# A change to a kernel

A Trainium2 kernel in raw Bass. Each change is traced through the code before it is run; then its result is given, and at the end why.

## The inputs

From the reference program:

~~~python
kernel_name = 'mk_seq_postln_d2_jaxref_r8_4bdee6'
~~~

The reference program's inputs, by name, type and shape:

~~~text
L0_attn_x: float32 [8, 256, 256]
L0_attn_Wq: float32 [16, 128, 256]
L0_attn_Wk: float32 [16, 128, 256]
L0_attn_Wv: float32 [16, 128, 256]
L0_ffn_router_w: float32 [256, 16]
L0_ffn_router_b: float32 [16]
L0_ffn_expert_w: float32 [256, 256]
L0_ffn_expert_b: float32 [256]
L1_attn_W: float32 [512, 256]
L1_attn_b: float32 [512]
L1_ffn_rms_weight: float32 [256]
L1_ffn_router_w: float32 [256, 8]
L1_ffn_w_gate: float32 [8, 256, 128]
L1_ffn_w_up: float32 [8, 256, 128]
L1_ffn_w_down: float32 [8, 128, 256]
L1_ffn_sw_gate: float32 [256, 128]
L1_ffn_sw_up: float32 [256, 128]
L1_ffn_sw_down: float32 [128, 256]
~~~

## The kernel

This version passes the check below. Parts that the changes do not touch are left out, as marked.

~~~python
import struct
from contextlib import ExitStack
import concourse.bass as bass
from concourse import mybir
F32 = mybir.dt.float32
BF16 = mybir.dt.bfloat16
I32 = mybir.dt.int32
F32R = mybir.dt.float32r
ACT = mybir.ActivationFunctionType
ALU = mybir.AluOpType
AX = mybir.AxisListType
P = 128
NB, T, C = 8, 256, 256
TT = T // P
NT = NB * TT
HC = 128
NH, HD = 16, 8
PAIRS = NH // 2
SLOTS = 6
KS = SLOTS * HD
# ... lines 21 to 35 left out
RUNS = (((0, 2), (0, 3), (0, 1)), ((0, 3), (0, 1), (0, 2)))
SPREAD = (SLOTS + 1, SLOTS)
KB = 3
# ... lines 39 to 41 left out
SCALE = float(HD) ** -0.5
LN_EPS = 1e-5
E0 = 16
TOP = NB * T // E0
# ... lines 46 to 49 left out
N_LATER = 12
# ... lines 51 to 61 left out
def program(nc, x_in, Wq, Wk, Wv, r0_w, r0_b, e0_w, e0_b, W1, b1, rms_w, r1_w, w_gate, w_up, w_down,
            sw_gate, sw_up, sw_down, out):
    with ExitStack() as whole:
# ... lines 65 to 68 left out
        m.xT = keep("xT", [P, 2, NB * T])
# ... lines 70 to 73 left out
        m.before = keep("before", [P, NB, E0], BF16)
        m.ones = keep("ones", [P, P])
        m.e0w = keep("e0w", [P, 2, C])
        m.e0b = keep("e0b", [P, C])
        m.e0b_3 = keep("e0b_3", [P, C], BF16)
        m.share = keep("share", [P, P], BF16)
        m.gain = keep("gain", [P, ROUNDS + 1, 3])
        m.fan = keep("fan", [P, 4])
        m.fans = keep("fans", [P, ROUNDS + 1, 4])
        m.first = keep("first", [P, 2, 4])
        m.short = keep("short", [P, 3], BF16)
        m.w1_nat = keep("w1_nat", [P, 4, C])
        m.b1 = keep("b1s", [P, 4])
        m.rms = keep("rms", [P, 2])
        m.r1w = keep("r1w", [P, 2, E1])
        with nc.sbuf_tensor("w", [P, 3, E1 + 1, 2, FF], F32) as m.w:
            attention(nc, m, x_in, Wq, Wk, Wv, r0_w, r0_b, e0_w, e0_b, W1, b1, rms_w, r1_w, w_gate, w_up, w_down,
                      sw_gate, sw_up, sw_down)
        rest_of_layers(nc, m, out)
class Kept:
    pass
def quantum(r):
    return 2.0 ** (BITS - LOW - 2 - 2 * r)
def attention(nc, m, x_in, Wq, Wk, Wv, r0_w, r0_b, e0_w, e0_b, W1, b1, rms_w, r1_w, w_gate, w_up, w_down,
              sw_gate, sw_up, sw_down):
    pieces_d = nc.dram_tensor("pieces", (2, 2, SLOTS + 1, 2, HD, PAIRS * T), BF16).ap()
    with ExitStack() as ctx:
        x, xT, sg, ident, half_neg = m.x, m.xT, m.sg, m.ident, m.half_neg
        def sb(name, shape, dt=F32):
            return ctx.enter_context(nc.sbuf_tensor(name, shape, dt))
        def psum(name, shape, dt=F32):
            return ctx.enter_context(nc.psum_tensor(name, shape, dt))
        def sem(name):
            return ctx.enter_context(nc.semaphore(name))
        def at_least(eng, s, n):
            if n > 0:
                eng.wait_ge(s, n)
        w_nat = sb("w_nat", [P, 3, P])
        wT = sb("wT", [P, 3 * P])
        ident_b = sb("ident_b", [P, P], BF16)
        causal = sb("causal", [P, 4, P], BF16)
        in_T = sb("in_T", [P, 2, T])
        rest = sb("rest", [P, 2, T])
        piece = sb("piece", [P, 2, 3, 2, T], BF16)
        kT = sb("kT", [P, KB, PAIRS, T], BF16)
        qT = sb("qT", [P, KB, 2, PAIRS, T], BF16)
        vaug = sb("vaug", [P, VB, TT, NH, VW])
        mx = sb("mx", [P, TT, 2, PAIRS])
        nmr = sb("nmr", [P, TT, 2, PAIRS])
        nm = sb("nm", [P, TT, 2, 3, PAIRS], BF16)
        nmT = sb("nmT", [2 * 3 * PAIRS, T], BF16)
        probs = sb("probs", [P, 2, 6, 512])
        oT = sb("oT", [P, 2, 2, 2, T])
        rden = sb("rden", [P, NH])
        attn = sb("attn", [P, TT, 2, PAIRS, HD])
        bst = sb("bst", [P, TT, 6])
        mv = sb("mv", [P, TT, 2])
        rstd = sb("rstd", [P, TT])
        shift = sb("shift", [P, TT])
        rb0 = sb("rb0", [P, E0])
        r0w = sb("r0w", [P, 2, E0])
        lg = sb("lg", [P, TT, E0])
        lgm = sb("lgm", [P, TT])
        e0b_hi = sb("e0b_hi", [P, C], BF16)
        e0b_mid = sb("e0b_mid", [P, C], BF16)
        e0b_low = sb("e0b_low", [P, C], BF16)
        e0b_rest = sb("e0b_rest", [P, C])
        misc = [psum(f"misc{i}", [P, 512]) for i in range(2)]
        abank = [psum(f"abank{i}", [P, 512]) for i in range(2)]
        bbank = [psum(f"bbank{i}", [P, 512]) for i in range(3)]
        obank = psum("obank", [P, 512])
        ld_w, ld_r = sem("ld_w"), sem("ld_r")
        ld_x = [sem(f"ld_x{b}") for b in range(NB)]
        consts = sem("consts")
        wT_ps, wT_sb = sem("wT_ps"), sem("wT_sb")
        inT_ps, inT_sb = sem("inT_ps"), sem("inT_sb")
# ... lines 150 to 156 stand in the diff
        b_ps, b_exp, b_cut, pv_ps, o_sb = sem("b_ps"), sem("b_exp"), sem("b_cut"), sem("pv_ps"), sem("o_sb")
        ot_ps = sem("ot_ps")
        ln_mv, ln_rs, ln_x, ln_last = sem("ln_mv"), sem("ln_rs"), sem("ln_x"), sem("ln_last")
        xT_ps, xT_sb = sem("xT_ps"), sem("xT_sb")
        lg_ps, lg_in, lg_sub, lg_exp, s_tok = sem("lg_ps"), sem("lg_in"), sem("lg_sub"), sem("lg_exp"), sem("s_tok")
# ... lines 162 to 168 stand in the diff
        NMT, QK, V, XT, LG, OT0, OT1, INT = range(MISC)
        ahead = {NMT: -1, QK: 2, V: 1, XT: -3, LG: -3, OT0: -2, OT1: -2, INT: 3}
        emptied = {NMT: (nmT_sb, 1, 1), QK: (part_r, 1, 1), V: (v_sb, 1, 1), XT: (xT_sb, 1, 1), LG: (lg_in, 1, 1),
                   OT0: (o_div, 2, 1), OT1: (o_div, 2, 2), INT: (inT_sb, 1, 1)}
        def in_misc(s, n):
            return uses(s)[n] and not (s >= NB and n in (XT, LG))
        def xt_bank(b):
            return misc[XT % 2] if b < LATE else abank[0]
        def lg_bank(b):
            return misc[LG % 2] if b < LATE else abank[1]
        def last_bank(t):
            return (abank[0], obank)[t]
        def chunk(k):
# ... lines 182 to 187 stand in the diff
            sp.dma_start(x[:, 0:TT, :], x_in[0].rearrange("(n p) c -> p n c", p=P)).then_inc(ld_x[0], 16)
            sp.dma_start(w_nat[:, 0, :], Wq[:, 0:HD, 0:HC]).then_inc(ld_w, 16)
# ... lines 190 to 205 stand in the diff
                    sp.wait_ge(q_zero, 2)
                    sp.wait_ge(k_ones, 2)
                    if b == 0:
# ... lines 209 to 219 stand in the diff
            for i in range(2):
                sp.dma_start(pieces_d[i, 0, SLOTS].rearrange("c d n -> (c d) n"),
                             qT[0:2 * HD, 0, 0, :, :].rearrange("p r t -> p (r t)")).then_inc(zeros, 16)
            write_pieces(0)
            read_rows(0)
# ... lines 225 to 232 stand in the diff
                     (m.rms[:, :], rms_w.rearrange("(k p) -> p k", p=P)),
                     (m.r1w[:, :, :], r1_w.rearrange("(k p) e -> p k e", p=P)),
                     (m.w[:, 0, 0], sw_gate.rearrange("(k p) f -> p k f", p=P)),
                     (m.w[:, 1, 0], sw_up.rearrange("(k p) f -> p k f", p=P)), (m.w[:, 2, 0], sw_down.rearrange("f (k d) -> f k d", k=2)),
# ... lines 237 to 245 stand in the diff
                if b + 2 < NB:
# ... lines 247 to 253 stand in the diff
            pool.memset(ident[:, :], 0.0).then_inc(pool_c, 1)
            pool.memset(ident_b[:, :], 0.0).then_inc(pool_c, 1)
            pool.memset(causal[:, :, :], 0.0).then_inc(pool_c, 1)
            pool.memset(half_neg[:, :], -0.5).then_inc(pool_c, 1)
            pool.wait_ge(pool_c, 4)
            for one in (ident, ident_b):
                pool.affine_select(out=one[:, :], in_=one[:, :], compare_op=ALU.not_equal, fill=1.0, base=0,
                                   pattern=[[-1, P]], channel_multiplier=1).then_inc(consts, 1)
            pool.affine_select(out=causal[:, :, :], in_=causal[:, :, :], compare_op=ALU.is_ge, fill=NEG, base=0,
                               pattern=[[0, 4], [-1, P]], channel_multiplier=1).then_inc(consts, 1)
            beside = vaug[:, :, :, :, HD:].rearrange("p b t h d -> p (b t h) d")
            pool.memset(beside, 0.0).then_inc(v_fixed, 1)
            pool.wait_ge(v_fixed, 1)
            pool.memset(beside[:, :, 0:1], 1.0).then_inc(v_fixed, 1)
            pool.memset(kT[:, :, :, :].rearrange("p b r t -> p (b r t)").bitcast(F32), TWO_ONES).then_inc(k_ones, 1)
            pool.memset(qT[:, 2, :, :, :].rearrange("p a r t -> p (a r t)").bitcast(F32), 0.0).then_inc(k_ones, 1)
            pool.memset(m.ones[:, :], 1.0).then_inc(pool_c, 1)
            pool.memset(m.same[:, 0, :], 0.0).then_inc(masks, 1)
            for c in range(NB):
                pool.wait_ge(masks, c + 1)
                pool.affine_select(out=m.same[:, 0, :], in_=m.same[:, 0, :], compare_op=ALU.not_equal, fill=1.0,
                                   base=-E0 * c, pattern=[[-1, E0]], channel_multiplier=1).then_inc(masks, 1)
            pool.wait_ge(masks, NB + 1)
            pool.tensor_copy(m.same[:, 1:, :], m.same[:, 0:1, :].to_broadcast([P, NB - 1, E0])).then_inc(masks, 1)
            pool.wait_ge(masks, NB + 2)
            pool.affine_select(out=m.before[:, :, :], in_=m.same[:, :, :], compare_op=ALU.is_gt, fill=0.0, base=0,
                               pattern=[[E0, NB], [0, E0]], channel_multiplier=-1).then_inc(masks, 1)
            pool.memset(m.share[:, :], 1.0 / 32).then_inc(tables, 1)
            pool.memset(m.short[:, 0:2], -(TOP - 1) / 8.0).then_inc(tables, 1)
            pool.memset(m.short[:, 2:3], -(NB * T - 2.0 * TOP) / 8.0).then_inc(tables, 1)
            for j in range(4):
                pool.memset(m.fan[:, j:j + 1], float(j)).then_inc(tables, 1)
            pool.memset(m.gain[:, 0, 0:2], quantum(0)).then_inc(tables, 1)
            pool.memset(m.gain[:, 0, 2:3], -quantum(0)).then_inc(tables, 1)
            pool.wait_ge(tables, 9)
            for r in range(ROUNDS + 1):
                pool.tensor_scalar(m.fans[:, r, :], m.fan[:, :], quantum(r), quantum(r - 1) if r > 0 else 0.0, ALU.mult,
                                   ALU.add).then_inc(tables, 1)
                if r > 0:
                    pool.tensor_scalar(m.gain[:, r, :], m.gain[:, 0, :], quantum(r) / quantum(0), None, ALU.mult
                                       ).then_inc(tables, 1)
            for i, unit in enumerate((1.0, 2.0 ** -LOW)):
# ... lines 296 to 302 stand in the diff
                pool.tensor_tensor(e0b_rest[:, :], m.e0b[:, :], e0b_hi[:, :], ALU.subtract).then_inc(bias_ok, 1)
                pool.wait_ge(bias_ok, 3)
                pool.tensor_copy(e0b_mid[:, :], e0b_rest[:, :]).then_inc(bias_ok, 1)
                pool.wait_ge(bias_ok, 4)
                pool.tensor_tensor(e0b_low[:, :], e0b_rest[:, :], e0b_mid[:, :], ALU.subtract).then_inc(bias_ok, 1)
            def cut(b, u, lo, hi):
                pool.wait_ge(b_exp, 12 * b + 6 * u + hi)
                w = P if lo == 0 else T
                part = probs[:, u, lo:hi, :].rearrange("p c (h t) -> p (c h) t", t=w)[:, :, 0:P]
                pool.affine_select(out=part, in_=part, compare_op=ALU.is_ge, fill=0.0, base=0,
                                   pattern=[[0, 8], [1, P]], channel_multiplier=-1).then_inc(b_cut, 1)
            def add_attn(b):
                for t in range(TT):
                    pool.wait_ge(o_div, TT * b + t + 1)
                    xv = x[:, TT * b + t, 0:HC].rearrange("p (r a d) -> p a r d", a=2, d=HD)
                    pool.tensor_tensor(xv, xv, attn[:, t, :, :, :], ALU.add).then_inc(added, 1)
            def scales(b):
                pool.wait_ge(ln_mv, b + 1)
                at_least(pool, ln_x, TT * b)
                pool.tensor_tensor(rstd[:, :], mv[:, :, 1], half_neg[:, 0:TT], ALU.pow).then_inc(ln_rs, 1)
                pool.wait_ge(ln_rs, 2 * b + 1)
# ... lines 324 to 330 stand in the diff
                if prev:
                    cut(s - 2, 1, 2, 6)
                if cur:
                    cut(s - 1, 0, 0, 2)
                    cut(s - 1, 0, 2, 6)
                if prev:
                    add_attn(s - 2)
                if cur:
                    cut(s - 1, 1, 0, 2)
            scales(LATE)
            cut(LATE + 1, 1, 2, 6)
            cut(LATE + 2, 0, 0, 2)
            cut(LATE + 2, 0, 2, 6)
            cut(LATE + 2, 1, 0, 2)
            cut(LATE + 2, 1, 2, 6)
            add_attn(LATE + 1)
            scales(LATE + 1)
            add_attn(LATE + 2)
            scales(LATE + 2)
            pool.wait_ge(tables, N_TABLES)
            pool.wait_ge(bias_ok, 8)
        N_CONST = 3
        @block.scalar
        def _(act):
            for i, w in ((1, Wk), (2, Wv)):
                act.dma_start(w_nat[:, i, :], w[:, 0:HD, 0:HC]).then_inc(ld_w, 16)
            act.dma_start(r0w[:, :, :], r0_w.rearrange("(k p) e -> p k e", p=P)).then_inc(ld_r, 16)
            act.dma_start(rb0[:, :], r0_b.partition_broadcast(P)).then_inc(ld_r, 16)
            def nmT_out(b):
                act.wait_ge(nmT_ps, b + 1)
                for par in range(2):
                    at_least(act, nm_rows[par], 16 * b)
                act.copy(nmT[:, :], misc[NMT % 2][:, :].bitcast(BF16)[0:48, 0:T]).then_inc(nmT_sb, 1)
                act.wait_ge(nmT_sb, b + 1)
                act.dma_start(qT[64 + KS:64 + KM, b % KB, 1, :, :], nmT[24:48, :]).then_inc(nm_rows[1], 16)
            def inT_out(b):
                act.wait_ge(inT_ps, b + 1)
                act.copy(in_T[:, b % 2, :], misc[INT % 2][:, 0:T]).then_inc(inT_sb, 1)
            def v_out(b):
                act.wait_ge(v_ps, b + 1)
                if b == 0:
                    act.wait_ge(v_fixed, 2)
                if b >= VB:
# ... lines 374 to 379 stand in the diff
                act.copy(piece[:, b % 2, 0, :, :], misc[QK % 2][:, :].rearrange("p (a t) -> p a t", a=2)
                         ).then_inc(part_hi, 1)
            def exps(b, k):
                n = 12 * b + k
                u = k // 6
                act.wait_ge(b_ps, n + 1)
                if k % 6 == 0:
                    at_least(act, pv_ps, 2 * b + u - 1)
                act.activation(probs[:, u, k % 6, :], bbank[n % 3][:, :], ACT.Exp, scale=SCALE).then_inc(b_exp, 1)
            def o_out(b, u):
                act.wait_ge(pv_ps, 2 * b + u + 1)
                if u == 0:
                    at_least(act, ot_ps, TT * (b - 1))
                act.copy(oT[:, b % 2, u, :, :], obank[:, :].rearrange("p (a t) -> p a t", a=2)).then_inc(o_sb, 1)
            def xT_out(b):
                act.wait_ge(xT_ps, b + 1)
                act.copy(xT[:, :, b * T:(b + 1) * T],
                         xt_bank(b)[:, :].rearrange("p (k t) -> p k t", k=2)).then_inc(xT_sb, 1)
            def normalise(b):
                act.wait_ge(ln_rs, 2 * b + 2)
                for t in range(TT):
                    xv = x[:, TT * b + t, :]
                    act.activation(xv, xv, ACT.Identity, bias=shift[:, t:t + 1], scale=rstd[:, t:t + 1]
                                   ).then_inc(ln_x, 1)
            def lg_out(b):
                act.wait_ge(lg_sub, b + 1)
                act.activation(sg[:, TT * b:TT * (b + 1), :], lg[:, :, :], ACT.Exp).then_inc(lg_exp, 1)
            def bias_rows():
                act.wait_ge(bias_ok, 5)
                for i, part in enumerate((e0b_hi, e0b_mid, e0b_low)):
                    rows = slice(32 * i, 32 * i + 32)
                    act.copy(m.e0b_3[rows, :], part[rows, :]).then_inc(bias_ok, 1)
            inT_out(0)
            act.wait_ge(wT_ps, 1)
            for i in range(2):
                at = slice(i * P, (i + 1) * P)
                act.copy(wT[:, at].rearrange("p (c d r) -> p r c d", c=2, d=HD),
                         misc[0][:, at].rearrange("p (r c d) -> p r c d", c=2, d=HD)).then_inc(wT_sb, 1)
            act.copy(wT[:, 2 * P:], misc[0][:, 2 * P:3 * P]).then_inc(wT_sb, 1)
            for s in range(-2, NB):
                def has(n):
                    return uses(s)[n]
                for k in range(12):
                    if k == NMT_SLOT and has(NMT):
# ... lines 424 to 435 stand in the diff
                    if k == NORM_SLOT and has(XT):
                        normalise(s - 3)
                    if k == V1_SLOTS[1] and has(OT0):
                        o_out(s - 2, 1)
                    if k == 11 and has(NMT):
                        o_out(s - 1, 0)
                    if k == SOFT_SLOT + 1 and has(LG):
                        lg_out(s - 3)
            nmT_out(LATE + 2)
            for k in range(12 - LAG, 12):
                exps(LATE + 1, k)
            normalise(LATE)
            for k in range(2):
                exps(LATE + 2, k)
            xT_out(LATE)
            for k in range(2, 4):
                exps(LATE + 2, k)
            o_out(LATE + 1, 1)
            for k in range(4, 9):
                exps(LATE + 2, k)
            lg_out(LATE)
            for k in range(9, 12):
                exps(LATE + 2, k)
            o_out(LATE + 2, 0)
            bias_rows()
            o_out(LATE + 2, 1)
            normalise(LATE + 1)
            xT_out(LATE + 1)
            act.wait_ge(ln_rs, 2 * NB)
            xv = x[:, TT * (NB - 1), :]
            act.activation(xv, xv, ACT.Identity, bias=shift[:, 0:1], scale=rstd[:, 0:1]).then_inc(ln_x, 1)
            lg_out(LATE + 1)
            for t in range(TT):
                tile = TT * (NB - 1) + t
                act.wait_ge(xT_ps, NB + t)
                act.copy(xT[:, :, tile * P:(tile + 1) * P],
                         last_bank(t)[:, 0:2 * P].rearrange("p (k t) -> p k t", k=2)).then_inc(xT_sb, 1)
            lg_out(LATE + 2)
        @block.vector
        def _(dve):
            ticks = [0]
            def tick(ins):
                ticks[0] += 1
                ins.then_inc(dve_c, 1)
                return ticks[0]
            for i in range(2):
                dve.memset(qT[:, i, :, :, :].rearrange("p a r t -> p (a r t)").bitcast(F32), 0.0).then_inc(q_zero, 1)
            def maxima(b, k):
                n = 12 * b + k
                u, c, par, pairs = chunk(k)
                t = 0 if c < 2 else 1
                dve.wait_ge(a_ps, n + 1)
                if k == 0:
                    at_least(dve, nm_tok, b)
                dve.tensor_reduce(mx[:, t, par, pairs[0]:pairs[-1] + 1],
                                  abank[n % 2][:, :].rearrange("p (h s) -> p h s", h=len(pairs)), AX.X,
                                  ALU.max).then_inc(a_max, 1)
            def neg_max(b):
                dve.wait_ge(a_max, 12 * (b + 1))
                at_least(dve, nmT_ps, b)
                top = mx[:, :, :, :].rearrange("p t a r -> p (t a) r")
                left = nmr[:, :, :, :].rearrange("p t a r -> p (t a) r")
                part = [nm[:, :, :, i, :].rearrange("p t a r -> p (t a) r") for i in range(3)]
                v = tick(dve.tensor_scalar(part[0], top, -1.0, None, ALU.mult))
                dve.wait_ge(dve_c, v)
                tick(dve.scalar_tensor_tensor(left, top, -1.0, part[0], ALU.mult, ALU.subtract))
                v = tick(dve.scalar_tensor_tensor(part[1], top, -1.0, part[0], ALU.mult, ALU.subtract))
                dve.wait_ge(dve_c, v)
                dve.tensor_tensor(part[2], left, part[1], ALU.subtract).then_inc(nm_tok, 1)
            def left_over(b):
                dve.wait_ge(part_hi, b + 1)
                at_least(dve, part_low, b)
                dve.tensor_tensor(rest[:, :, :], misc[QK % 2][:, :].rearrange("p (a t) -> p a t", a=2),
                                  piece[:, b % 2, 0, :, :], ALU.subtract).then_inc(part_r, 1)
            def middle(b):
                dve.wait_ge(part_r, b + 1)
                dve.tensor_copy(piece[:, b % 2, 1, :, :], rest[:, :, :]).then_inc(part_mid, 1)
            def low(b):
                dve.wait_ge(part_mid, b + 1)
                dve.tensor_tensor(piece[:, b % 2, 2, :, :], rest[:, :, :], piece[:, b % 2, 1, :, :], ALU.subtract
                                  ).then_inc(part_low, 1)
            def residual(b, t):
# ... lines 518 to 520 left out
                at_least(dve, o_div, tile)
                v = tick(dve.reciprocal(rden[:, :], o[:, :, HD]))
                dve.wait_ge(dve_c, v)
                at_least(dve, added, tile - 1)
                dve.tensor_tensor(attn[:, t, :, :, :].rearrange("p a r d -> p (a r) d"), o[:, :, 0:HD],
                                  rden[:, :].unsqueeze(2).to_broadcast([P, NH, HD]), ALU.mult
                                  ).then_inc(o_div, 1)
            def statistics(b):
# ... lines 529 to 531 left out
                at_least(dve, ln_x, TT * b)
                for t in range(TT):
                    dve.wait_ge(dve_c, v)
                    v = tick(dve.bn_aggr(mv[:, t, :], bst[:, t, :]))
                dve.wait_ge(dve_c, v)
                tick(dve.tensor_scalar(mv[:, :, 0], mv[:, :, 0], -1.0, None, ALU.mult))
                dve.tensor_scalar(mv[:, :, 1], mv[:, :, 1], LN_EPS, None, ALU.add).then_inc(ln_mv, 1)
            def softmax_a(b):
                dve.wait_ge(lg_ps, b + 1)
                at_least(dve, lg_exp, b)
                dve.tensor_tensor(lg[:, :, :], lg_bank(b)[:, 0:TT * E0].rearrange("p (t e) -> p t e", e=E0),
                                  rb0[:, :].unsqueeze(1).to_broadcast([P, TT, E0]), ALU.add
                                  ).then_inc(lg_in, 1)
                dve.wait_ge(lg_in, b + 1)
                v = tick(dve.tensor_reduce(lgm[:, :], lg[:, :, :], AX.X, ALU.max))
                dve.wait_ge(dve_c, v)
                dve.tensor_tensor(lg[:, :, :], lg[:, :, :], lgm[:, :].unsqueeze(2).to_broadcast([P, TT, E0]),
                                  ALU.subtract).then_inc(lg_sub, 1)
            def softmax_b(b):
                dve.wait_ge(lg_exp, b + 1)
                sv = sg[:, TT * b:TT * (b + 1), :]
                v = tick(dve.tensor_reduce(lgm[:, :], sv, AX.X, ALU.add))
                dve.wait_ge(dve_c, v)
                v = tick(dve.reciprocal(lgm[:, :], lgm[:, :]))
                dve.wait_ge(dve_c, v)
                dve.tensor_tensor(sv, sv, lgm[:, :].unsqueeze(2).to_broadcast([P, TT, E0]), ALU.mult
                                  ).then_inc(s_tok, 1)
            for s in range(-2, NB):
                def has(n):
                    return uses(s)[n]
                for k in range(12):
                    if k == 0 and has(NMT):
                        neg_max(s - 1)
                    if k == SOFT_SLOT and has(LG):
                        softmax_a(s - 3)
                    if 0 <= s < NB:
                        maxima(s, k)
                    if k == REST_SLOT and has(QK):
                        left_over(s + 2)
                    if k == MID_SLOT and has(QK):
                        middle(s + 2)
                    if k == LOW_SLOT and has(QK):
                        low(s + 2)
                    if k in RES_SLOTS and has(OT0):
                        residual(s - 2, RES_SLOTS.index(k))
                    if k == SOFTB_SLOT and has(LG):
                        softmax_b(s - 3)
                    if k == STAT_SLOT and has(XT):
                        statistics(s - 3)
            neg_max(LATE + 2)
            statistics(LATE)
            softmax_a(LATE)
            for t in range(TT):
                residual(LATE + 1, t)
            softmax_b(LATE)
            statistics(LATE + 1)
            for t in range(TT):
                residual(LATE + 2, t)
            statistics(LATE + 2)
            softmax_a(LATE + 1)
            dve.wait_ge(ln_rs, 2 * NB)
            xv = x[:, TT * NB - 1, :]
            dve.tensor_scalar(xv, xv, rstd[:, 1:2], shift[:, 1:2], ALU.mult, ALU.add).then_inc(ln_last, 1)
            softmax_b(LATE + 1)
            softmax_a(LATE + 2)
            softmax_b(LATE + 2)
        @block.tensor
        def _(pe):
            def keep_warm(n):
                for _ in range(n):
                    pe.matmul(bbank[0][:, :].rearrange("p (h s) -> p h s", h=4), ident_b[:, :], causal[:, :, :],
                              start=True, stop=True)
            pe.wait_ge(consts, N_CONST)
            keep_warm(6)
            def scores_a(b, k):
# ... lines 607 to 614 stand in the diff
                pe.matmul(bank[:, :].rearrange("p (h s) -> p h s", h=len(pairs))[:, :, w - P:w], ident_b[:, :],
                          causal[:, 0:len(pairs), :], start=True, stop=False, skip_group_check=True)
                for j, pair in enumerate(pairs):
                    mm = pe.matmul(bank[:, j * w:(j + 1) * w], qT[:, b % KB, par, pair, t * P:(t + 1) * P],
                                   kT[:, b % KB, pair, 0:w], start=False, stop=True, skip_group_check=True)
                mm.then_inc(a_ps, 1)
            def scores_b(b, k):
                n = 12 * b + k
                u, c, par, pairs = chunk(k)
                bank = bbank[n % 3]
                if k < 2:
                    pe.wait_ge(nm_rows[k], 16 * (b + 1))
                at_least(pe, b_exp, n - 2)
                w, t0, s0 = (P, P, P) if c < 2 else (T, 0, 0)
                for j, pair in enumerate(pairs):
                    mm = pe.matmul(bank[:, j * w:(j + 1) * w], kT[:, b % KB, pair, s0:s0 + P],
                                   qT[:, b % KB, par, pair, t0:T], start=True, stop=True)
                mm.then_inc(b_ps, 1)
            def values(b, u, par):
                if par == 0:
                    pe.wait_ge(b_cut, 4 * b + 2 * u + 2)
                    at_least(pe, o_sb, 2 * b + u)
                for j in range(4):
                    h = 8 * u + 2 * j + par
                    pe.matmul(obank[32 * j:32 * j + 32, par * T:(par + 1) * T], vaug[:, b % VB, 0, h, :],
                              probs[:, u, 2 + 2 * (j // 2) + par, (j % 2) * T:(j % 2 + 1) * T],
                              start=True, stop=False)
                for j in range(4):
                    h = 8 * u + 2 * j + par
                    mm = pe.matmul(obank[32 * j:32 * j + 32, par * T + P:(par + 1) * T], vaug[:, b % VB, 1, h, :],
                                   probs[:, u, par, j * P:(j + 1) * P], start=False, stop=True)
                if par == 1:
                    mm.then_inc(pv_ps, 1)
            def free_bank(s, n):
                if (s, n) == (-3, INT):
                    return
                if (s, n) == (-1, V):
                    return pe.wait_ge(wT_sb, 3)
                a, m = max((a, m) for a in (s - 1, s) for m in range(n % 2, MISC, 2) if in_misc(a, m) and (a, m) < (s, n))
                read, per_sequence, nth = emptied[m]
                pe.wait_ge(read, per_sequence * (a + ahead[m]) + nth)
            def nm_rows_T(b):
                free_bank(b - ahead[NMT], NMT)
                pe.wait_ge(nm_tok, b + 1)
                for t in range(TT):
                    mm = pe.transpose(misc[NMT % 2][:, :].bitcast(BF16)[0:48, t * P:(t + 1) * P],
                                      nm[:, t, :, :, :].rearrange("p a i r -> p (a i r)"), ident_b[:, :])
                mm.then_inc(nmT_ps, 1)
            def o_T(b, t):
                free_bank(b - ahead[OT0], OT0 + t)
                if t == 0:
                    pe.wait_ge(o_sb, 2 * (b + 1))
                for par in range(2):
                    for u in range(2):
                        g = par * 2 + u
                        mm = pe.transpose(misc[(OT0 + t) % 2][:, g * P:(g + 1) * P],
                                          oT[:, b % 2, u, par, t * P:(t + 1) * P], ident[:, :])
                mm.then_inc(ot_ps, 1)
            def in_tr(b):
                free_bank(b - ahead[INT], INT)
                pe.wait_ge(ld_x[b], 16)
                for t in range(TT):
                    mm = pe.transpose(misc[INT % 2][:, t * P:(t + 1) * P], x[:, TT * b + t, 0:HC], ident[:, :])
                mm.then_inc(inT_ps, 1)
            def project(b):
                free_bank(b - ahead[QK], QK)
                pe.wait_ge(inT_sb, b + 1)
                if b == 0:
                    pe.wait_ge(wT_sb, 2)
                for a in range(2):
                    mm = pe.matmul(misc[QK % 2][:, a * T:(a + 1) * T], wT[:, a * P:(a + 1) * P], in_T[:, b % 2, :],
                                   start=True, stop=True)
                mm.then_inc(qk_ps, 1)
            def project_v(b):
# ... lines 689 to 798 left out
            for par in range(2):
                values(LATE + 2, 1, par)
# ... lines 801 to 815 left out
def rest_of_layers(nc, m, out):
    shares = nc.dram_tensor("shares", (Q, E1 * QN), F32).ap()
    with ExitStack() as ctx:
# ... lines 819 to 823 left out
        def sem(name):
            return ctx.enter_context(nc.semaphore(name))
        def at_least(eng, s, n):
            if n > 0:
                eng.wait_ge(s, n)
# ... lines 829 to 919 left out
        def row(weights, r):
# ... lines 921 to 964 left out
        def normalise(eng, i, q, tiles):
            eng.wait_ge(ln_rs[i], 2 * (q + 1))
            for n in tiles:
                n += QT * q
                if eng is nc.scalar:
                    w = nc.scalar.activation(x[:, n, :], x[:, n, :], ACT.Identity, bias=shift[:, 0, n:n + 1],
                                             scale=rstd[:, 0, n:n + 1])
                else:
                    w = eng.tensor_scalar(x[:, n, :], x[:, n, :], rstd[:, 0, n:n + 1], shift[:, 0, n:n + 1], ALU.mult,
                                          ALU.add)
                w.then_inc((ln_act if eng is nc.scalar else ln_dve)[i], 1)
        def normed(eng, i, q):
            if ON_DVE[i] > 0:
                eng.wait_ge(ln_dve[i], ON_DVE[i] * (q + 1))
            eng.wait_ge(ln_act[i], (QT - ON_DVE[i]) * (q + 1))
# ... lines 980 to 982 left out
        def _(sp):
            def store(q):
                normed(sp, 2, q)
                for h in range(2):
                    sp.dma_start(out[2 * q + h].rearrange("(n p) c -> p n c", p=P),
                                 x[:, QT * q + TT * h:QT * q + TT * (h + 1), :]).then_inc(stored, 16)
            def share_row(k):
                q, e = divmod(k, E1)
                if e == 0:
                    sp.wait_ge(wrow_sb, q + 1)
                    sp.dma_start(shares[q].rearrange("(r t) -> r t", t=P), wrow[:, q % 2, :]).then_inc(w_out, 16)
                    sp.wait_ge(w_out, 16 * (q + 1))
                if k >= WB:
                    sp.wait_ge(uw_ok, routed(k - WB) + 1)
                sp.dma_start(wb[:, k % WB, :], shares[q, e * QN:(e + 1) * QN].partition_broadcast(P)
# ... lines 998 to 1004 left out
            sp.wait_ge(stored, 16 * NB)
        @block.gpsimd
        def _(pool):
# ... lines 1008 to 1013 left out
            for r in range(3 * EX):
                pool.wait_ge(whi_ok, r + 1)
                pool.tensor_tensor(row(w_lo, r).bitcast(F32R), row(m.w, r), row(w_hi, r), ALU.subtract
# ... lines 1017 to 1043 left out
            late = slice(QN // 2, QN)
            def expert(i, side):
                if 0 < i <= Q * EX:
                    j = i - 1
                    at_least(pool, dn_ps, 2 * (j - 1))
                    for h in range(2):
                        at = slice(h * QN // 2, (h + 1) * QN // 2)
# ... lines 1051 to 1053 left out
                if i < Q * EX and i % EX > 0:
                    pool.wait_ge(uw_ok, i + 1)
                    at_least(pool, lo_ok, 2 * (i - 1))
# ... lines 1057 to 1061 left out
        def _(act):
# ... lines 1063 to 1080 left out
            for r in range(3, ROUNDS + 1):
                for i in range(done, min(2 * (r - HIGH_FROM), 3 * EX)):
                    act.copy(row(w_hi, i).bitcast(F32R), row(m.w, i)).then_inc(whi_ok, 1)
# ... lines 1084 to 1086 left out
            for i in range(done, 3 * EX):
                act.copy(row(w_hi, i).bitcast(F32R), row(m.w, i)).then_inc(whi_ok, 1)
            act.copy(r1_hi[:, :, :].bitcast(F32R), m.r1w[:, :, :]).then_inc(r1_ok, 1)
            act.wait_ge(act_c, 1)
            def x2_out(q):
                for k in range(2):
                    act.wait_ge(x2_ps, 2 * q + k + 1)
                    at_least(act, z_ps, 4 * (q - 1))
# ... lines 1095 to 1102 left out
            def scaled(q, tiles):
                act.wait_ge(ln_rs[1], 2 * (q + 1))
                at_least(act, xr_ps, 2 * q)
# ... lines 1106 to 1109 left out
            def share_out(q):
                act.wait_ge(wrow_ps, q + 1)
                at_least(act, w_out, 16 * (q - 1))
# ... lines 1113 to 1142 left out
            def expert(i, side):
                if 0 < i <= Q * EX:
                    j = i - 1
                    at_least(act, dn_ps, 2 * (j - 1))
                    for h, ready in enumerate((act_ok, act_b)):
                        at = slice(h * QN // 2, (h + 1) * QN // 2)
                        act.wait_ge(ready, j + 1)
                        act.copy(act_hi[:, j % 2, at].bitcast(F32R), act_in[:, j % 2, at]).then_inc(hi_ok, 1)
                if i < Q * EX:
                    act.wait_ge(gu_ps, 2 * i + 1)
                    at_least(act, act_ok, i - 1)
                    at_least(act, act_b, i - 1)
# ... lines 1155 to 1158 left out
        def _(dve):
# ... lines 1160 to 1168 left out
            for r in range(ROUNDS):
                now, then = thresholds(r), thr[:, (r + 1) % 2, :]
                at_least(dve, cand_ok, r)
# ... lines 1172 to 1246 left out
            def recur(q, k):
                dve.wait_ge(g_ok, 2 * q + k + 1)
                dve.wait_ge(z_sb, 4 * q + 2 * k + 2)
                for h in range(2):
                    at = slice(T * h, T * (h + 1))
# ... lines 1252 to 1260 left out
            def scaled(q, tiles):
                dve.wait_ge(ln_rs[1], 2 * (q + 1))
                at_least(dve, xr_ps, 2 * q)
# ... lines 1264 to 1273 left out
            def route_in(q):
                dve.wait_ge(lg_ps, q + 1)
                at_least(dve, w_ok, q)
# ... lines 1277 to 1292 left out
            def route_weights(q):
# ... lines 1294 to 1304 left out
                at_least(dve, wrow_ps, q - 1)
                dve.scalar_tensor_tensor(w1[:, q % 2, :, :].rearrange("p e n -> p n e"), left[:, :, :], 0.5,
                                         red[:, :].unsqueeze(2).to_broadcast(wide), ALU.mult, ALU.mult).then_inc(w_ok, 1)
            def stage(g, q):
# ... lines 1309 to 1315 left out
                elif g == TURN:
                    for k in range(2):
                        dve.wait_ge(x2_sb, 2 * q + k + 1)
                        at_least(dve, z_ps, 4 * (q - 1))
# ... lines 1320 to 1345 left out
            early, late = slice(0, QN // 2), slice(QN // 2, QN)
            def gated(i):
# ... lines 1348 to 1352 left out
                if e == 0:
                    at_least(dve, lo_ok, 2 * (i - 1))
# ... lines 1355 to 1360 left out
                else:
                    k = i // EX * E1 + e - 1
                    dve.wait_ge(wb_in[k % WB], 16 * (k // WB + 1))
                    at_least(dve, act_ok, i - 1)
                    at_least(dve, act_b, i - 1)
                    dve.tensor_tensor(uw[:, i % 2, :], ub[:, :], wb[:, k % WB, :], ALU.mult).then_inc(uw_ok, 1)
                    dve.wait_ge(uw_ok, i + 1)
                    at_least(dve, lo_ok, 2 * (i - 1))
# ... lines 1369 to 1383 left out
        def _(pe):
# ... lines 1385 to 1392 left out
            def y0_piece(k):
# ... lines 1394 to 1397 left out
                dst = y0[q][t // 2][:, (t % 2) * C:(t % 2 + 1) * C]
                if part < 2:
                    pe.matmul(dst, xT[:, part, n * P:(n + 1) * P], m.e0w[:, part, :], start=(part == 0), stop=False)
                else:
                    pe.matmul(dst, m.share[:, :], m.e0b_3[:, :], start=False, stop=True).then_inc(y0_ps, 1)
            same = m.same[:, :, :].rearrange("p c e -> p (c e)")
            before = m.before[:, :, :].rearrange("p c e -> p (c e)")
            for r in range(ROUNDS):
                tot_r = tr[1][:, 4 * (r % 2):4 * (r % 2) + 3]
                at_least(pe, cand_ok, r)
# ... lines 1408 to 1429 left out
            def three_passes(dst, a, b, first=True, last=True, shared_bank=False):
                for n, (u, v) in enumerate(((0, 0), (0, 1), (1, 0))):
                    w = pe.matmul(dst, a[u].bitcast(F32R), b[v].bitcast(F32R), start=first and n == 0,
                                  stop=last and n == 2, skip_group_check=shared_bank)
                return w
            def linear(q, k):
                for j in range(2):
                    d = 2 * j + k
                    at_least(pe, z_sb, 4 * q + 2 * k + j - 1)
                    if q == 0 and k == 0 and j == 0:
                        pe.wait_ge(y0_add, 2 * QT)
                    for c in range(2):
                        if k == 0 and j == 0:
                            pe.wait_ge(x2_low, 2 * q + c + 1)
                        at = slice(d * P, (d + 1) * P)
# ... lines 1445 to 1464 left out
            def logits(q):
# ... lines 1466 to 1468 left out
                for t in range(QT):
                    for k in range(2):
                        at = slice(t * P, (t + 1) * P)
# ... lines 1472 to 1496 left out
            def gate_up(i):
# ... lines 1498 to 1504 left out
                for j, (bank, free) in enumerate(((gb, mul_ok), (ub, uw_ok))):
                    at_least(pe, free, i)
# ... lines 1507 to 1510 left out
            def down(i):
                q, e = divmod(i, EX)
                for t in range(QT):
                    if t % 2 == 0:
                        pe.wait_ge(hi_ok, 2 * i + t // 2 + 1)
                        pe.wait_ge(lo_ok, 2 * i + t // 2 + 1)
                        if e == 0:
                            at_least(pe, dn_add, 2 * (q - 1) + t // 2 + 1)
                    at = slice(t * P, (t + 1) * P)
# ... lines 1520 to 1536 left out
def kernel(**inputs):
# ... lines 1538 to 1546 left out
    out = nc.dram_tensor("out", (NB, T, C), F32, kind="ExternalOutput").ap()
    program(nc, *args, out)
    return run_bass_kernel_spmd(nc, [arrays], core_ids=[0]).results[0]["out"]
~~~

## The check

Each version is built for the chip and then run in the instruction-level simulator with its race detector on. The run must end, and the outputs must be finite and agree with the reference within bounds. A version can fail by a data race, a semaphore race, a deadlock, NaN or inf, wrong values, a read of memory that it has not written, or a refusal by the build. The simulator fills memory that was never written with NaN and refuses most reads of bytes that still belong to an earlier tile.

## Change 1, to the kernel above

~~~diff
--- before.py
+++ after.py
@@ -150,7 +150,7 @@
         qk_ps, v_ps, v_sb = sem("qk_ps"), sem("v_ps"), sem("v_sb")
         part_hi, part_r, part_mid, part_low = sem("part_hi"), sem("part_r"), sem("part_mid"), sem("part_low")
         spread, zeros, k_ones = sem("spread"), sem("zeros"), sem("k_ones")
-        qk_rows = [sem(f"qk_rows{i}") for i in range(2)]
+        qk_rows = [[sem(f"{name}_rows{i}") for i in range(2)] for name in ("k_and_even_q", "odd_q")]
         a_ps, a_max = sem("a_ps"), sem("a_max")
         nm_tok, nmT_ps, nmT_sb = sem("nm_tok"), sem("nmT_ps"), sem("nmT_sb")
         nm_rows = [sem(f"nm_rows{par}") for par in range(2)]
@@ -162,7 +162,7 @@
         o_div, added = sem("o_div"), sem("added")
         v_fixed, q_zero = sem("v_fixed"), sem("q_zero")
         dve_c, act_c, pool_c = sem("dve_c"), sem("act_c"), sem("pool_c")
-        ld_later, masks = sem("ld_later"), sem("masks")
+        ld_later, ld_e0b, masks = sem("ld_later"), sem("ld_e0b"), sem("masks")
         tables, bias_ok = sem("tables"), sem("bias_ok")
         def uses(s):
             return [0 <= s + ahead[n] < NB for n in range(MISC)]
@@ -182,6 +182,14 @@
             u, c = divmod(k, 6)
             js = range(4) if c < 2 else (range(0, 2) if c < 4 else range(2, 4))
             return u, c, c % 2, [4 * u + j for j in js]
+        def spread_run(eng, b, a, j):
+            (lo, hi), row = RUNS[a][j], sum(h - l for l, h in RUNS[a][:j])
+            eng.dma_start(pieces_d[b % 2, a, row:row + hi - lo].rearrange("i c d (r t) -> (c d r) i t", t=T),
+                          piece[:, b % 2, lo:hi, a, :]).then_inc(spread, 16)
+        def rows_of(eng, b, a, par):
+            rows = slice(64 * par, 64 * par + SPREAD[a] * HD)
+            dst = qT[rows, b % KB, par, :, :] if a == 0 else kT[rows, b % KB, :, :]
+            eng.dma_start(dst, pieces_d[b % 2, a, 0:SPREAD[a], par]).then_inc(qk_rows[1 if a == 0 and par == 1 else 0][b % 2], 16)
         block = ctx.enter_context(nc.Block())
         @block.sync
         def _(sp):
@@ -190,16 +198,13 @@
             def load_x(b):
                 sp.dma_start(x[:, TT * b:TT * (b + 1), :],
                              x_in[b].rearrange("(n p) c -> p n c", p=P)).then_inc(ld_x[b], 16)
-            def spread_run(b, a, j):
-                (lo, hi), row = RUNS[a][j], sum(h - l for l, h in RUNS[a][:j])
-                sp.dma_start(pieces_d[b % 2, a, row:row + hi - lo].rearrange("i c d (r t) -> (c d r) i t", t=T),
-                             piece[:, b % 2, lo:hi, a, :]).then_inc(spread, 16)
             def write_pieces(b):
-                at_least(sp, qk_rows[b % 2], 64 * (b // 2))
+                for par in range(2):
+                    at_least(sp, qk_rows[par][b % 2], (48, 16)[par] * (b // 2))
                 for ready, runs in ((part_hi, (2, 1)), (part_mid, (0, 2)), (part_low, (1, 0))):
                     sp.wait_ge(ready, b + 1)
-                    for a in range(2):
-                        spread_run(b, a, runs[a])
+                    for a in range(2 if b > 0 else 1):
+                        spread_run(sp, b, a, runs[a])
             def read_rows(b):
                 sp.wait_ge(spread, 96 * (b + 1))
                 if b < KB:
@@ -209,11 +214,9 @@
                         sp.wait_ge(zeros, 32)
                 else:
                     sp.wait_ge(b_ps, 12 * (b - KB + 1))
-                for a in range(2):
+                for a in (1, 0) if b > 0 else (0,):
                     for par in range(2):
-                        rows = slice(64 * par, 64 * par + SPREAD[a] * HD)
-                        dst = qT[rows, b % KB, par, :, :] if a == 0 else kT[rows, b % KB, :, :]
-                        sp.dma_start(dst, pieces_d[b % 2, a, 0:SPREAD[a], par]).then_inc(qk_rows[b % 2], 16)
+                        rows_of(sp, b, a, par)
             load_x(1)
             load_x(2)
             sp.wait_ge(q_zero, 1)
@@ -225,8 +228,8 @@
             load_x(3)
             write_pieces(1)
             read_rows(1)
-            for b in range(4, NB):
-                load_x(b)
+            load_x(4)
+            write_pieces(2)
             later = [(m.e0w[:, :, :], e0_w.rearrange("(k p) c -> p k c", p=P)), (m.e0b[:, :], e0_b.partition_broadcast(P)),
                      (m.w1_nat[:, :, :], W1.rearrange("(n p) c -> p n c", p=P)),
                      (m.b1[:, :], b1.rearrange("(n p) -> p n", p=P)),
@@ -237,9 +240,7 @@
                      (m.w[:, 0, 1:], w_gate.rearrange("e (k p) f -> p e k f", p=P)),
                      (m.w[:, 1, 1:], w_up.rearrange("e (k p) f -> p e k f", p=P)),
                      (m.w[:, 2, 1:], w_down.rearrange("e f (k d) -> f e k d", k=2))]
-            for dst, src in later:
-                sp.dma_start(dst, src, allow_slow_non_contiguous=True).then_inc(ld_later, 16)
-            write_pieces(2)
+            turns = ((1,), (0,), (2, 3), (4, 5, 6, 7, 8), (9,), (10,), (11,), ())
             for b in range(NB):
                 sp.wait_ge(nmT_sb, b + 1)
                 sp.dma_start(qT[KS:KM, b % KB, 0, :, :], nmT[0:24, :]).then_inc(nm_rows[0], 16)
@@ -247,7 +248,11 @@
                     read_rows(b + 2)
                 if b + 3 < NB:
                     write_pieces(b + 3)
-            sp.wait_ge(ld_later, 16 * N_LATER)
+                if b + 5 < NB:
+                    load_x(b + 5)
+                for i in turns[b]:
+                    sp.dma_start(*later[i], allow_slow_non_contiguous=True).then_inc(ld_e0b if i == 1 else ld_later, 16)
+            sp.wait_ge(ld_later, 16 * (N_LATER - 1))
         N_LDW = 16 * 3
         @block.gpsimd
         def _(pool):
@@ -296,7 +301,7 @@
                 pool.tensor_scalar(m.first[:, i, :], m.fan[:, :], quantum(i * FIRST_LOW), -0.5 * unit, ALU.mult, ALU.add
                                    ).then_inc(tables, 1)
             def bias_parts():
-                pool.wait_ge(ld_later, 16 * N_LATER)
+                pool.wait_ge(ld_e0b, 16)
                 pool.memset(m.e0b_3[:, :], 0.0).then_inc(bias_ok, 1)
                 pool.tensor_copy(e0b_hi[:, :], m.e0b[:, :]).then_inc(bias_ok, 1)
                 pool.wait_ge(bias_ok, 2)
@@ -324,7 +329,7 @@
                 pool.tensor_tensor(shift[:, :], mv[:, :, 0], rstd[:, :], ALU.mult).then_inc(ln_rs, 1)
             for s in range(-2, NB):
                 cur, prev = 0 <= s - 1 < NB, 0 <= s - 2 < NB
-                if s == 2:
+                if s == 4:
                     bias_parts()
                 if 0 <= s - 3 < NB:
                     scales(s - 3)
@@ -374,6 +379,16 @@
                     act.wait_ge(pv_ps, 2 * (b - VB + 1))
                 act.copy(vaug[:, b % VB, :, :, 0:HD],
                          misc[V % 2][:, 0:T].rearrange("p (t h d) -> p t h d", t=TT, d=HD)).then_inc(v_sb, 1)
+            def first_runs():
+                act.wait_ge(part_mid, 1)
+                spread_run(act, 0, 1, 2)
+                act.wait_ge(part_low, 1)
+                spread_run(act, 0, 1, 0)
+            def first_rows():
+                act.wait_ge(spread, 96)
+                act.wait_ge(k_ones, 2)
+                for par in range(2):
+                    rows_of(act, 0, 1, par)
             def high(b):
                 act.wait_ge(qk_ps, b + 1)
                 at_least(act, spread, 96 * (b - 1))
@@ -424,12 +439,19 @@
                         nmT_out(s - 1)
                     if k == HI_SLOT and has(QK):
                         high(s + 2)
+                        if s == -2:
+                            act.wait_ge(part_hi, 1)
+                            spread_run(act, 0, 1, 1)
+                        if s == -1:
+                            first_rows()
                     if k == VOUT_SLOT and has(V):
                         v_out(s + 1)
                     if k == XT_SLOT and has(XT):
                         xT_out(s - 3)
                     if k == 11 and has(INT):
                         inT_out(s + 3)
+                        if s == -2:
+                            first_runs()
                     b, kb = (s - 2, k + 12 - LAG) if k < LAG else (s - 1, k - LAG)
                     if 0 <= b < NB:
                         exps(b, kb)
@@ -607,8 +629,8 @@
                 n = 12 * b + k
                 u, c, par, pairs = chunk(k)
                 bank = abank[n % 2]
-                if k == 0:
-                    pe.wait_ge(qk_rows[b % 2], 64 * (b // 2 + 1))
+                if k < 2:
+                    pe.wait_ge(qk_rows[k][b % 2], (48, 16)[k] * (b // 2 + 1))
                 at_least(pe, a_max, n - 1)
                 w = P if c < 2 else T
                 t = 0 if c < 2 else 1
~~~

### Trace

1. The hunks in order.
- `qk_rows` becomes two pairs: `[0]` for k and even q, `[1]` for odd q.
- `ld_e0b` is added.
- `spread_run` and `rows_of` move up and take an engine.
- `write_pieces` waits on both families and, for b=0, writes only a=0.
- `read_rows` issues a=(1,0), or only a=0 for b=0.
- `load_x(5..7)` and the `later` loads move into the sync loop under `turns`.
- The final wait drops to 11 loads.
- `bias_parts` waits on `ld_e0b` and moves to s=4.
- ScalarE gains `first_runs`, `first_rows` and one run inside the HI slot.
- `scores_a` waits at k=0 and k=1.

2. Row semaphore arithmetic. `rows_of` picks index 1 only for `a == 0 and par == 1`. Per batch, `[0]` receives k par 0, k par 1 and q par 0, which is 48; `[1]` receives 16. For b=0 sync issues q par 0 and par 1 and ScalarE issues both k DMAs: again 48 and 16. `(48, 16)[k] * (b // 2 + 1)` gives 48/16 for b=0 and b=1, 96/32 for b=2, and 192/64 for b=7. These agree.

3. Does each chunk wait for its own operands? `chunk(k)` returns `c % 2` as par, so k=0 has par 0 and k=1 has par 1. Chunk 0 reads `qT[:, ., 0]` and all of `kT`, both under index 0. Chunk 1 reads `qT[:, ., 1]`, under index 1. Chunks 2 to 11 follow on the same in-order engine. The -max rows go into `qT` after `nmT_sb`, hence after `a_max` 12(b+1), which needs chunk 1 as well; so they cannot precede the odd-q DMA.

4. Are all six runs of b=0 written? Sync with a=0 takes `runs[0]`: j = 2, 0, 1 after hi, mid, low. ScalarE takes a=1 with j=1 after `part_hi` 1, j=2 after `part_mid` 1 and j=0 after `part_low` 1, which matches the old order (1, 2, 0). `RUNS[1]` has (0,1) at j=1, (0,2) at j=2 and (0,3) at j=0, so each run reads only pieces finished by then. Six DMAs give `spread` 96.

5. Can `spread` reach 96 with a run of b=0 unfinished? Sync enters `write_pieces(1)` only after `read_rows(0)` passes `sp.wait_ge(spread, 96)`. Until then the only increments possible are the six of b=0, so 96 means all of them, whichever queue issued them. The Trainium skill warns that the full count alone shows a DMA landed and that one queue gives no completion order; the full sum is what is waited for. ScalarE's `act.wait_ge(spread, 96)` in `first_rows` may be reached later with a higher count, which still implies the first 96.

6. `first_rows` writes `kT` rows 0:48 and 64:112. Pool's memset of `kT` is the first `k_ones` increment, and `act.wait_ge(k_ones, 2)` covers it. The omitted `zeros` and `q_zero` waits concern `qT` and `pieces_d[i, 0, SLOTS]`. The k reads take `pieces_d[0, 1, 0:6]`, because `SPREAD[1]` is SLOTS, and never touch the zero slot. Sync still waits on `zeros` before the q rows.

7. Reuse of the DRAM pieces. `write_pieces(2)` overwrites `pieces_d[0]` after `[0][0]` ≥ 48 and `[1][0]` ≥ 16, which covers ScalarE's two k reads as well as the two q reads. At b=7 the waits are 144 and 48, matching batches 1, 3 and 5. Reuse of `piece[0]`: `high(2)` waits `spread` 96, and VectorE's mid and low writes follow through `part_hi` and `part_r`.

8. Does ScalarE block itself? At s=-2 the HI slot runs `high(0)`, then `act.wait_ge(part_hi, 1)`, its own increment. At k=11 `inT_out(1)` comes first, then the waits for `part_mid` and `part_low`. VectorE makes those in `left_over(0)`, `middle(0)` and `low(0)`, which need only `part_hi` and one another. At s=-1 `first_rows` comes after `high(1)` and needs sync's three q runs. Sync issues those on the same part semaphores, after an earlier wait that comes from a VectorE memset. INT at s=-2 is batch 1 and QK is batches 0 and 1, so all three new branches are taken. No cycle appears.

9. x loads. Batches 0 to 4 are issued before the loop; `load_x(b + 5)` issues 5, 6, 7 at b = 0, 1, 2. `load_x(5)` follows `write_pieces(3)`, which needs `high(3)`, `middle(3)` and `low(3)` at s=1, together with `nmT_sb` 1 from s=1. `in_tr(5)` belongs to s=2. `load_x(6)` needs s=2 work and serves s=3; `load_x(7)` needs s=3 work and serves s=4. Each consumer lies a step after its load's prerequisites and waits on `ld_x[b]`.

10. Later loads. The list holds e0w, e0b, w1, b1, rms, r1w, three shared weights and three expert weights: 12 entries. `turns` has eight tuples and names 0 to 11 once each. Index 1 alone uses `ld_e0b`; the other 11 reach 176, the final wait. `m.e0b` is first read by Pool after `ld_e0b` 16. Lines 689-798 and 801-815 are left out, so a wait on `ld_later` there cannot be examined; nothing printed shows one.

11. `bias_parts` at s=4 needs index 1, issued at sync's b=0 after s=1 work, so Pool's wait closes. Its `bias_ok` counts are unchanged, and `bias_rows` waits 5 only in the tail, after the loop. `m.w` is allocated around `attention`, so late weight DMAs share no bytes with attention buffers, and sync's last wait keeps the block open for them.

12. New operands: the ScalarE DMAs are plain copies from SBUF to DRAM and DRAM to SBUF in bf16, of the shapes sync already used. The Trainium skill lists the ACT queue as a hardware descriptor path for plain copies. Three more semaphores are added.

13. Weighing: no fault was found. The riskiest new access is ScalarE's k-row read and `kT` write for batch 0, closed by `act.wait_ge(spread, 96)` and `act.wait_ge(k_ones, 2)` ahead of it and by the 48 count at PE and in `write_pieces(2)`. The expected result is a pass, with the unseen tail lines as the remaining doubt.

Verdict before the run: it passes the check (chance of passing: 88 in 100).

### Result

The version passed the check. It also gave the right result on a Trainium2 chip.

## Why change 1 passed

A near version failed with a data race:

~~~text
RaceCondition: Single-core race (core 0)
READ(kT) without proper synchronization with prior op WRITE(kT) that updates qk_rows10 to 16, but this READ only waited on qk_rows10 >= 0. The prior op is SDMA packets on HWDGE queue of Activation (qActDynamicHW) engines 0,1,2,3,4,5 (#8 on engine 0).
Prior Instruction I-499 : ACT DMACopy out=[dt.bfloat16@kT_set+393216:[[6144, 48], [1, 1], [1, 2048]]] in=[dt.bfloat16@pieces_set+245760:[[32768, 6], [2048, 8], [1, 2048]]] queue=qActDynamicHW mode=Copy oob_is_err=True cce_op=AluOpType.bypass single_packet=False ant_dge_precooked=False  update:S[qk_rows10]+=16
[cut]
~~~

From that version to this one:

~~~diff
--- before.py
+++ after.py
@@ -151,5 +151,5 @@
         part_hi, part_r, part_mid, part_low = sem("part_hi"), sem("part_r"), sem("part_mid"), sem("part_low")
         spread, zeros, k_ones = sem("spread"), sem("zeros"), sem("k_ones")
-        qk_rows = [[sem(f"qk_rows{par}{i}") for i in range(2)] for par in range(2)]
+        qk_rows = [[sem(f"{name}_rows{i}") for i in range(2)] for name in ("k_and_even_q", "odd_q")]
         a_ps, a_max = sem("a_ps"), sem("a_max")
         nm_tok, nmT_ps, nmT_sb = sem("nm_tok"), sem("nmT_ps"), sem("nmT_sb")
@@ -190,5 +190,5 @@
             rows = slice(64 * par, 64 * par + SPREAD[a] * HD)
             dst = qT[rows, b % KB, par, :, :] if a == 0 else kT[rows, b % KB, :, :]
-            eng.dma_start(dst, pieces_d[b % 2, a, 0:SPREAD[a], par]).then_inc(qk_rows[par][b % 2], 16)
+            eng.dma_start(dst, pieces_d[b % 2, a, 0:SPREAD[a], par]).then_inc(qk_rows[1 if a == 0 and par == 1 else 0][b % 2], 16)
         block = ctx.enter_context(nc.Block())
         @block.sync
@@ -201,5 +201,5 @@
             def write_pieces(b):
                 for par in range(2):
-                    at_least(sp, qk_rows[par][b % 2], 32 * (b // 2))
+                    at_least(sp, qk_rows[par][b % 2], (48, 16)[par] * (b // 2))
                 for ready, runs in ((part_hi, (2, 1)), (part_mid, (0, 2)), (part_low, (1, 0))):
                     sp.wait_ge(ready, b + 1)
@@ -215,6 +215,6 @@
                 else:
                     sp.wait_ge(b_ps, 12 * (b - KB + 1))
-                for par in range(2):
-                    for a in range(2 if b > 0 else 1):
+                for a in (1, 0) if b > 0 else (0,):
+                    for par in range(2):
                         rows_of(sp, b, a, par)
             load_x(1)
@@ -631,5 +631,5 @@
                 bank = abank[n % 2]
                 if k < 2:
-                    pe.wait_ge(qk_rows[k][b % 2], 32 * (b // 2 + 1))
+                    pe.wait_ge(qk_rows[k][b % 2], (48, 16)[k] * (b // 2 + 1))
                 at_least(pe, a_max, n - 1)
                 w = P if c < 2 else T
~~~

The place most likely to break was chunk 0 of `scores_a`. Its matmul takes `kT[:, b % KB, pair, 0:w]`, all 128 partitions, so it reads both k row groups (0:48 and 64:112) although it uses only even q. `rows_of` therefore sends both k DMAs and even q to `qk_rows[0]`, odd q alone to `qk_rows[1]`, and `(48, 16)[k] * (b // 2 + 1)` asks for three DMAs before chunk 0 and one before chunk 1.

The near version counted by parity: `qk_rows[par][b % 2]`, with 32 for each. Chunk 0 then waited for k par 0 and q par 0 only. The message names the missing DMA: ACT's write at `kT_set+393216`, which is 64 × 6144, partition 64, 48 rows, from `pieces_set+245760` (a=1, par=1), updating `qk_rows10`. The read "only waited on qk_rows10 >= 0". The part of the message printed here does not name the reading instruction; chunk 0 of batch 0 is the likely one, since chunk 1 would have waited for `qk_rows[1]`.

The deciding rule, that a read needs proper synchronization with every DMA that fills its bytes, comes from the message; the Trainium skill agrees that a DMA's data has landed only at its full increment. `write_pieces` uses the same 48/16 split, so reuse of the DRAM pieces waits for the same four reads.

The trace in hindsight. The forecast was right. Step 3 decided it: chunk 0 reads "all of `kT`, both under index 0", with step 2's 48 = three DMAs of 16 behind it. Step 10 leaves open a `ld_later` wait in lines left out; the simulator pass settles that no such wait stopped or raced this run. Step 9 places `in_tr` by `ahead` because its call stands in left-out lines; the pass shows its order did not deadlock.

To carry over. When one semaphore for several DMAs is split so that a reader can start earlier, list the partitions the first reader actually touches: a matmul over all partitions of `kT` needs every k row DMA in the group it waits for, whatever its own parity.
